# A change to a kernel

A Trainium2 kernel in raw Bass. Each change is traced through the code before it is run; then its result is given, and at the end why.

## The inputs

From the reference program:

~~~python
kernel_name = 'mk_gnn_resnorm_d1_gnn_r32_950bf6'
~~~

The reference program's inputs, by name, type and shape:

~~~text
x: float32 [50000, 128]
src: int32 [50000]
dst: int32 [50000]
edge_attr_3: float32 [50000, 3]
edge_weight: float32 [50000]
L0_gnn_W_up0: float32 [32, 32]
L0_gnn_W_up1: float32 [32, 32]
L0_gnn_mlp_w0: float32 [8, 64]
L0_gnn_mlp_b0: float32 [64]
L0_gnn_mlp_w1: float32 [64, 64]
L0_gnn_mlp_b1: float32 [64]
L0_gnn_mlp_w2: float32 [64, 128]
L0_gnn_mlp_b2: float32 [128]
L0_gnn_W_out0: float32 [64, 32]
L0_gnn_W_out1: float32 [64, 32]
~~~

## The kernel

This version passes the check below. Parts that the changes do not touch are left out, as marked.

~~~python
from contextlib import ExitStack
import concourse.bass as bass
from concourse import mybir
from concourse.alu_op_type import AluOpType as ALU
F32 = mybir.dt.float32
I32 = mybir.dt.int32
ACT = mybir.ActivationFunctionType
AX_X = mybir.AxisListType.X
P = 128
N = 50000
E = 50000
D = 128
MUL = 32
NB = 8
HID = 64
AVG = 16.0
EPS = 1e-5
G = 4
ROWE = G * P
UNITS = -(-E // ROWE)
FULL = E // ROWE
TILES = UNITS * G
PAIRS = UNITS // 2
LAG = 4
STATS_AFTER = 4
NORM_AFTER = STATS_AFTER + 1
RATE = 2 / 3
PRE = 7
DENSE_FROM = 3
SPARE = 3 * P
MIDW = 9 * MUL
ROWS = 13
CHUNK = P * ROWS
CHUNKS = N // CHUNK
REST = N - CHUNKS * CHUNK
PIECE = 2500
PIECES = N // PIECE
ROUNDS = 3
SSTEPS = 5 + 3 * ROUNDS
RSQRT_BITS = float(0x5f3759df)
assert UNITS % 2 == 0 and LAG % 2 == 0 and UNITS <= P and FULL == UNITS - 1 and FULL >= 96
assert CHUNKS % 2 == 0 and N % PIECE == 0 and REST <= P
def bass_gnn(nc, x, src, dst, edge_vec, edge_len, W_up0, W_up1, w0, b0, w1, b1, w2, b2, W_out0, W_out1, out):
    acc = nc.dram_tensor("acc", (N + SPARE, D), F32, kind="Internal").ap()
    ctx = ExitStack()
    with ctx:
        def sb(name, shape, dt=F32):
            return ctx.enter_context(nc.sbuf_tensor(name, shape, dt))
        def psum(name, shape):
            return ctx.enter_context(nc.psum_tensor(name, shape, F32))
        def sem(name):
            return ctx.enter_context(nc.semaphore(name))
        ident = sb("ident", [P, P])
        backward = sb("backward", [P, P])
        earlier = sb("earlier", [P, P])
        dump_row = sb("dump_row", [P, 2], I32)
        dump_rowf = sb("dump_rowf", [P, 2])
        zeros = sb("zeros", [P, SPARE // P, D])
        centers = sb("centers", [P, NB])
        up_raw = sb("up_raw", [P, D])
        up = sb("up", [P, D])
        mlp0 = sb("mlp0", [G * NB, 2, 2 * HID])
        mlp1 = sb("mlp1", [2 * HID, 2 * HID])
        mlp2 = sb("mlp2", [2 * HID, 2, D])
        start = sb("start", [HID, 2])
        bias0 = sb("bias0", [2 * HID, 1])
        bias1 = sb("bias1", [2 * HID, 1])
        bias2 = sb("bias2", [P, D])
        out_raw = sb("out_raw", [P, 2, 2 * MUL])
        outw = sb("outw", [P, 2, 2 * MUL])
        src_raw = sb("src_raw", [UNITS, G, P], I32)
        dst_raw = sb("dst_raw", [UNITS, G, P], I32)
# ... lines 73 to 83 left out
        pieces = sb("pieces", [1, UNITS])
# ... lines 85 to 87 left out
        scatter_orders = sb("scatter_orders", [1, UNITS], I32)
# ... lines 89 to 97 left out
        gap_all = sb("gap_all", [P, UNITS, G])
        index = sb("index", [P, UNITS + LAG, 2, G], I32)
        vec_all = sb("vec_all", [P, TILES, 3])
        vec_sq = sb("vec_sq", [P, TILES, 3])
        norm = sb("norm", [P, TILES])
        len_all = sb("len_all", [P, TILES])
        len_clip = sb("len_clip", [P, TILES])
        basis_all = sb("basis_all", [P, TILES, NB])
        index_now = sb("index_now", [P, 2, 2, G], I32)
        sender = sb("sender", [P, 2, G, D])
        basis = sb("basis", [P, 2, G * NB])
        dst_now = sb("dst_now", [P, 2, G])
        basisT = sb("basisT", [G * NB, 2, P])
        senderT = sb("senderT", [P, 2, G * P])
        hid0 = sb("hid0", [2 * HID, 2, 2 * P])
        hid1 = sb("hid1", [2 * HID, 2, 2 * P])
        same = sb("same", [P, 2, G, P])
# ... lines 115 to 142 left out
        cleared = sem("cleared")
        consts = sem("consts")
        loaded = sem("loaded")
        edges_in = sem("edges_in")
        edges_f32 = sem("edges_f32")
        tile_ends = sem("tile_ends")
        planes = sem("planes")
        ends_ps = sem("ends_ps")
        act_planes = sem("act_planes")
        acc_init = sem("acc_init")
        spare_rows = sem("spare_rows")
        table_step = sem("table_step")
        tables = sem("tables")
        dve_pre = sem("dve_pre")
        act_pre = sem("act_pre")
        dump_ready = sem("dump_ready")
        prepared = sem("prepared")
        spans_ready = sem("spans_ready")
        weights = sem("weights")
        zeroed = sem("zeroed")
        index_in = sem("index_in")
        pool_staged = sem("pool_staged")
        pool_passed = sem("pool_passed")
        gathered = [sem(f"gathered{b}") for b in range(2)]
# ... lines 167 to 198 left out
        WEIGHT_DMAS = 1 + 3 + G + 2 + 2 + 4 + 1 + 4
        SPANS = [(0, 4 * G), (4 * G, TILES)]
        def load_edges(engine, arrays):
            for to, v, w in arrays:
                flat = v if w == 1 else v.rearrange("e c -> (e c)")
                rows = to[:, :, :].rearrange("r q p -> r (q p)") if w == 1 else to[:, :, :, :].rearrange("r q p c -> r (q p c)")
                engine.dma_start(rows[0:96, :], flat[0:96 * ROWE * w].rearrange("(r e) -> r e", r=96)
                                 ).then_inc(edges_in, 16)
            engine.wait_ge(cleared, 4)
            for to, v, w in arrays:
                flat = v if w == 1 else v.rearrange("e c -> (e c)")
                rows = to[:, :, :].rearrange("r q p -> r (q p)") if w == 1 else to[:, :, :, :].rearrange("r q p c -> r (q p c)")
                for r0, r1 in ((96, FULL), (FULL, UNITS)):
                    n = (min(E, r1 * ROWE) - r0 * ROWE) * w
                    engine.dma_start(rows[r0:r1, 0:n // (r1 - r0)],
                                     flat[r0 * ROWE * w:r0 * ROWE * w + n].rearrange("(r e) -> r e", r=r1 - r0)
                                     ).then_inc(edges_in, 16)
        def column(v):
            return v.rearrange("(k a) -> k a", a=1)
        def wide(a, axis, n):
            a = a.unsqueeze(axis)
            shape = list(a.shape)
            shape[axis] = n
            return a.broadcast_to(shape)
        def turns(a, w):
            return a.rearrange("p (j w) (q r) -> p w q j r", w=2, r=2)[:, w]
        def row_tiles(a, w):
            return a[:, 2 * w:2 * w + 2, 0:UNITS].rearrange("p q (j r) -> p q j r", r=2)
        @block.sync
        def _(sp):
            load_edges(sp, [(dst_raw, dst, 1), (vec_raw, edge_vec, 3)])
            sp.wait_ge(zeroed, 1)
            sp.dma_start(acc[N:N + SPARE, :].rearrange("(p k) d -> p k d", p=P), zeros[:, :, :]).then_inc(spare_rows, 16)
            for k in range(PIECES):
                if k >= 1:
                    sp.wait_ge(acc_init, 16 * k)
                rows = slice(N - (k + 1) * PIECE, N - k * PIECE)
                to, of = (a[rows, :].rearrange("n d -> (n d)").rearrange("(p f) -> p f", p=P) for a in (acc, x))
                sp.dma_start(to, of).then_inc(acc_init, 16)
            sp.wait_ge(acc_init, 16 * PIECES)
            sp.wait_ge(tables, 1)
            def load(h, b):
                c = 2 * h + b
                sp.wait_ge(stats_ready, c + 1)
                sp.wait_ge(normed_ready, c + 1)
                sp.dma_start(total[:, bass.ds(2 * (h % 2) + b, 1), :, :].rearrange("p b r d -> p (b r d)"),
                             acc[bass.ds(N - CHUNK - c * CHUNK, CHUNK), :].rearrange("(p r) d -> p (r d)", p=P)
                             ).then_inc(total_in[b], 16)
            def landed(j):
                for b in range(2):
                    for i in range(2, G):
                        sp.wait_ge(scattered[b][i], 16 * j + 16)
            def store(h, b):
                c = 2 * h + b
                sp.wait_ge(normed_ready, c + 5)
                sp.dma_start(out[bass.ds(N - CHUNK - c * CHUNK, CHUNK), :].rearrange("(p r) d -> p (r d)", p=P),
                             normed[:, b, :, :].rearrange("p r d -> p (r d)")).then_inc(stored[b], 16)
            def orders_of(at):
                order = sp.value_load(dense_orders[0:1, bass.ds(at, 1)], min_val=0, max_val=2 * CHUNKS - 2)
                return [(order // 4, b, (order // 2 if b else order) % 2) for b in range(2)]
            def pair(j, stores=True):
                if stores:
                    for h, b, now in orders_of(j + 1):
                        with sp.If(now):
                            store(h, b)
                for h, b, now in orders_of(j + NORM_AFTER):
                    with sp.If(now):
                        landed(j)
                        load(h, b)
            with sp.Fori(0, PAIRS - 1) as j:
                pair(j)
            pair(PAIRS - 1, stores=False)
            landed(PAIRS - 1)
            done = sp.value_load(done_count[0:1, 0:1], min_val=0, max_val=CHUNKS - 1)
            with sp.If(done % 2):
                load(done // 2, 1)
            with sp.If(CHUNKS - 1 - done):
                with sp.Fori((done + 1) // 2, CHUNKS // 2) as h:
                    for b in range(2):
                        load(h, b)
            sp.wait_ge(stats_ready, CHUNKS + 1)
            sp.wait_ge(normed_ready, CHUNKS + 1)
            sp.dma_start(total[0:REST, CHUNKS % 4, 0, :], acc[0:REST, :]).then_inc(total_in[0], 16)
            for b in range(2):
                sp.wait_ge(stored[b], 16 * (CHUNKS // 2 + 2 - b))
        @block.gpsimd
        def _(pool):
            pool.memset(src_raw[96:UNITS, :, :], 0).then_inc(cleared, 1)
            pool.iota(dst_raw[96:UNITS, :, :], [[0, G], [1, P]], base=N + 2 * P, channel_multiplier=0).then_inc(cleared, 1)
            pool.memset(len_raw[96:UNITS, :, :], 0.0).then_inc(cleared, 1)
            pool.memset(vec_raw[96:UNITS, :, :, :], 0.0).then_inc(cleared, 1)
            pool.wait_ge(cleared, 4)
            pool.iota(dump_row[:, :], [[P, 2]], base=N, channel_multiplier=1).then_inc(cleared, 1)
            for a in (up_raw[:, :], mlp0[:, :, :], mlp1[:, :], mlp2[:, :, :]):
                pool.memset(a, 0.0)
            pool.memset(out_raw[:, :, :], 0.0).then_inc(consts, 1)
            for k in range(NB):
                pool.memset(centers[:, k:k + 1], k / (NB - 1))
            pool.memset(ident[:, :], 0.0)
            pool.memset(backward[:, :], 0.0)
            pool.iota(by_index[:, :], [[1, PAIRS]], base=0, channel_multiplier=0,
                      allow_small_or_imprecise_dtypes=True)
            pool.memset(final[:, :], 0.0)
            pool.memset(dense_orders[:, :], 0)
            pool.memset(meet[:, :], 0.0)
            for a in least:
                pool.memset(a[:, :], float(N))
            pool.memset(earlier[:, :], 1.0).then_inc(consts, 1)
            pool.wait_ge(consts, 2)
            pool.affine_select(out=ident[:, :], in_=ident[:, :], compare_op=ALU.not_equal, fill=1.0,
                               base=0, pattern=[[-1, P]], channel_multiplier=1).then_inc(consts, 1)
            pool.affine_select(out=backward[:, :], in_=backward[:, :], compare_op=ALU.not_equal, fill=1.0,
                               base=1 - UNITS, pattern=[[1, P]], channel_multiplier=1).then_inc(consts, 1)
            pool.affine_select(out=earlier[:, :], in_=earlier[:, :], compare_op=ALU.is_gt, fill=0.0,
                               base=0, pattern=[[-1, P]], channel_multiplier=1).then_inc(consts, 1)
            def stage(s, b, gathers=True, scatters=True, reused=True):
                if reused:
                    pool.wait_ge(gathered[b], 8 * G * ((min(s, UNITS) if isinstance(s, int) else s) - b))
                if scatters:
                    pool.wait_ge(rows_ready, s - LAG + 1)
                first, last = (0 if gathers else 1), (2 if scatters else 1)
                pool.tensor_copy(index_now[:, b, first:last, :], index[:, bass.ds(s, 1), first:last, :]
                                 .rearrange("p s a i -> p (s a) i")).then_inc(pool_staged, 1)
            def step(s, b, gathers=True, scatters=True, reused=True, loop=True, following=None):
                v, c = s - LAG, (b + LAG) % 2
                if scatters:
                    order = pool.value_load(scatter_orders[0:1, bass.ds(v, 1)], min_val=0, max_val=4 * PIECES)
                    pool.wait_ge(acc_init, 16 * (order // 4) + 16)
                    meets = [order % 2] + (G - 1) * [(order // 2) % 2]
                pool.wait_ge(pool_staged, s + 1)
                if gathers and reused:
                    pool.wait_ge(senderT_ps, s - 1)
                if scatters:
                    pool.wait_ge(msg_ready, v + 1)
                pool.sem_inc(pool_passed, 1)
                for i in range(G):
                    if gathers:
                        pool.indirect_dma_start(sender[:, b, i, :], None, x,
                                                bass.IndirectOffsetOnAxis(ap=index_now[:, b, 0, i:i + 1], axis=0)
                                                ).then_inc(gathered[b], 16)
                    if scatters:
                        if i >= 1:
                            before = scattered[c][i - 1], 8 * (v - c) + 16
                        else:
                            before = scattered[1 - c][G - 1], 8 * (v - c) + 16 * c
                        if i >= 2:
                            pool.wait_ge(scattered[c][i - 2], 8 * (v - c) + 16)
                        elif loop:
                            pool.wait_ge(scattered[1 - c][G - 2 + i], 8 * (v - c) + 16 * c)
                        if loop:
                            pool.wait_ge(before[0], before[1] - 16 + 16 * meets[i])
                        elif i >= 1 or s > LAG:
                            pool.wait_ge(*before)
                        pool.sem_inc(pool_passed, 1)
                        pool.indirect_dma_start(acc, bass.IndirectOffsetOnAxis(ap=index_now[:, b, 1, i:i + 1], axis=0),
                                                msg[:, c, i, :], None, compute_op=ALU.add
                                                ).then_inc(scattered[c][i], 16)
                    if i == 1 and following is not None:
                        stage(s + 1, 1 - b, **following)
# ... lines 358 to 373 left out
        def _(pe):
            pe.wait_ge(consts, 5)
            pe.wait_ge(edges_f32, 1)
            pe.wait_ge(edges_in, 16 * 12)
# ... lines 378 to 381 left out
            for c, to in enumerate(ps_vec):
                for q in range(G):
                    mm = pe.transpose(to[:, q, 0:UNITS], vec_raw[:, q, :, c], backward[0:UNITS, 0:UNITS])
                mm.then_inc(planes, 1)
            pe.wait_ge(tile_ends, 2)
            for a, to in ((low_raw, ps_low), (high_raw, ps_high)):
                for q in range(G):
                    mm = pe.transpose(to[0:1, q, 0:UNITS], a[:, q:q + 1], backward[0:UNITS, 0:UNITS])
                mm.then_inc(ends_ps, 1)
            pe.wait_ge(weights, 5)
            pe.wait_ge(act_planes, 4)
            pe.wait_ge(prepared, 3)
            pe.wait_ge(index_in, 1)
            pe.wait_ge(loaded, 16 * WEIGHT_DMAS)
            def turn(u, k):
                b = k % 2
                pe.wait_ge(basis_staged, u + 1)
                if k >= 1:
                    pe.wait_ge(hid1_ready, u)
                pe.transpose(ps_hid[0:G * NB, 2, :], basis[:, b, :], ident[:, :]).then_inc(basisT_ps, 1)
                if k >= 1:
                    pe.wait_ge(same_ready, u)
# ... lines 404 to 418 left out
            def hidden1(u, k):
                pe.wait_ge(hid0_ready, u + 1)
                pe.matmul(ps_hid[:, 2:4, :], mlp1[:, :], hid0[:, k % 2, :], start=True, stop=True
                          ).then_inc(hid1_ps, 1)
# ... lines 423 to 448 left out
            def project_out(v, k):
# ... lines 450 to 458 left out
                mm.then_inc(msg_ps, 1)
            def unit(u, k, following=True, tail=False):
                if not tail:
                    hidden0(u, k)
                    project_up(u, k)
                if k >= 1:
                    sums(u - 1, k - 1, 0)
                if not tail:
                    hidden1(u, k)
                if k >= 1:
                    sums(u - 1, k - 1, 1)
                if not tail:
                    radial(u, k)
                if following and not tail:
                    turn(u + 1, k + 1)
                if k >= 1:
                    project_out(u - 1, k - 1)
# ... lines 476 to 478 left out
            with pe.Fori(1, PAIRS - 1) as j:
                for k in range(2):
                    unit(2 * j + k, 4 + k)
            unit(UNITS - 2, UNITS - 2)
            unit(UNITS - 1, UNITS - 1, following=False)
            unit(UNITS, UNITS, tail=True)
        @block.scalar
        def _(act):
            load_edges(act, [(src_raw, src, 1), (len_raw, edge_len, 1)])
            act.wait_ge(consts, 1)
            act.dma_start(up_raw[0:MUL, 0:MUL], W_up0).then_inc(loaded, 16)
            for c in range(3):
                rows = up_raw[MUL + c:MUL + c + 3 * (MUL - 1) + 1:3, MUL * (c + 1):MUL * (c + 2)]
                act.dma_start(rows, W_up1).then_inc(loaded, 16)
            for i in range(G):
                act.dma_start(mlp0[NB * i:NB * (i + 1), i // 2, HID * (i % 2):HID * (i % 2 + 1)], w0
                             ).then_inc(loaded, 16)
            for s in range(2):
                half = slice(HID * s, HID * (s + 1))
                act.dma_start(mlp1[half, half], w1).then_inc(loaded, 16)
                act.dma_start(mlp2[half, s, :], w2).then_inc(loaded, 16)
                act.dma_start(bias0[half, :], column(b0)).then_inc(loaded, 16)
                act.dma_start(bias1[half, :], column(b1)).then_inc(loaded, 16)
            act.dma_start(bias2[:, :], b2.partition_broadcast(P)).then_inc(loaded, 16)
            for b in range(2):
                act.dma_start(start[:, b:b + 1], column(b0)).then_inc(stored[b], 16)
            for h in range(2):
                for k in range(2):
                    w = W_out0 if h == 0 and k == 0 else W_out1
                    act.dma_start(out_raw[2 * MUL * k:2 * MUL * (k + 1), h, MUL * k:MUL * (k + 1)], w
                                 ).then_inc(loaded, 16)
            len_units = len_all[:, :].rearrange("p (v i) -> p v i", i=G)
            vec_units = vec_all[:, :, :].rearrange("p (v i) c -> p v i c", i=G)
            for k, (a, to) in enumerate([(ps_len, len_units)] + [(ps_vec[c], vec_units[:, :, :, c]) for c in range(3)]):
                act.wait_ge(planes, 3 + k)
                for w in range(2):
                    mm = act.copy(turns(to, w), row_tiles(a, w))
                mm.then_inc(act_planes, 1)
            def prepare(n):
                t0, t1 = SPANS[n]
                act.wait_ge(dve_pre, PRE * n + 2)
                act.activation(basis_all[:, t0:t1, :], basis_all[:, t0:t1, :], ACT.Square, scale=float(NB - 1)
                               ).then_inc(act_pre, 1)
                act.wait_ge(act_pre, 3 * n + 1)
                act.activation(basis_all[:, t0:t1, :], basis_all[:, t0:t1, :], ACT.Exp, scale=-0.5
                               ).then_inc(act_pre, 1)
                act.wait_ge(dve_pre, PRE * n + 5)
                act.activation(norm[:, t0:t1], norm[:, t0:t1], ACT.Sqrt).then_inc(act_pre, 1)
            prepare(0)
            act.wait_ge(loaded, 16 * WEIGHT_DMAS)
            act.mul(up[:, :], up_raw[:, :], MUL ** -0.5).then_inc(weights, 1)
            by = 1.0 / (AVG * (2 * MUL) ** 0.5)
            for k in range(4):
                for h in range(2):
                    rows = slice(MUL * k, MUL * (k + 1))
                    y = 3 ** 0.5 if k == 2 or (k == 0 and h == 1) else 1.0
                    mm = act.mul(outw[rows, h, :], out_raw[rows, h, :], by * y)
                mm.then_inc(weights, 1)
            def stage(u, k):
                b = k % 2
# ... lines 539 to 545 left out
            def msg_out(v, k):
                b = k % 2
                act.wait_ge(msg_ps, v + 1)
                if k >= 2:
                    for i in range(2, G):
                        act.wait_ge(scattered[b][i], 8 * (v - b))
                act.copy(msg[:, b, :, 0:MUL], ps_msg[:, :, 0:MUL])
                act.copy(msg[:, b, :, MUL:D].rearrange("p i (k c) -> p i c k", c=3),
                         ps_msg[:, :, MUL:D].rearrange("p i (c k) -> p i c k", c=3)).then_inc(msg_ready, 1)
            def turned(u, k, stage_next=True):
                b = k % 2
                act.wait_ge(basisT_ps, u + 1)
                act.copy(basisT[:, b, :], ps_hid[0:G * NB, 2, :]).then_inc(basisT_ready, 1)
                act.wait_ge(senderT_ps, u + 1)
                act.copy(senderT[:, b, :], ps_sT[:, :]).then_inc(senderT_ready, 1)
                if stage_next:
                    stage(u + 2, k)
            def unit(u, k, tail=False):
                b = k % 2
                if not tail:
                    act.wait_ge(hid0_ps, u + 1)
                    act.activation(hid0[:, b, :], ps_hid[:, 0:2, :].rearrange("p q e -> p (q e)"), ACT.Silu,
                                   bias=bias0[:, :]).then_inc(hid0_ready, 1)
                if k >= 1:
                    sums_out(u - 1, k - 1, 0)
                if not tail:
                    act.wait_ge(hid1_ps, u + 1)
                    act.activation(hid1[:, b, :], ps_hid[:, 2:4, :].rearrange("p q e -> p (q e)"), ACT.Silu,
                                   bias=bias1[:, :]).then_inc(hid1_ready, 1)
                if k >= 1:
                    sums_out(u - 1, k - 1, 1)
                if not tail and not (isinstance(u, int) and u + 1 >= UNITS):
                    turned(u + 1, k + 1, stage_next=not isinstance(u, int) or u + 3 < UNITS)
                if k >= 1:
                    msg_out(u - 1, k - 1)
            act.wait_ge(prepared, 4)
            act.wait_ge(spans_ready, 2)
            act.sem_inc(stats_ready, 2)
            act.sem_inc(normed_ready, 4)
            def normalise(h, b, part, rows=ROWS, parts=P, store=False):
                c = 2 * h + b
                if part == 0:
                    act.wait_ge(shift_ready, c + 1)
                    act.wait_ge(stored[b], 16 * h + 16)
                quarter = bass.ds(2 * (h % 2) + b, 1)
                half = (rows + 1) // 2
                for r in (range(half, rows) if part else range(half)):
                    mm = act.activation(normed[0:parts, b, r, :],
                                        total[0:parts, quarter, r, :].rearrange("p b d -> p (b d)"), ACT.Identity,
                                        scale=rstd[0:parts, b, r:r + 1], bias=shift[0:parts, b, r:r + 1])
                if part == 0 and rows > 1:
                    return
                mm.then_inc(normed_ready, 1)
                if not store:
                    return
                act.wait_ge(normed_ready, c + 5)
                if parts == P:
                    to = out[bass.ds(N - CHUNK - c * CHUNK, CHUNK), :].rearrange("(p r) d -> p (r d)", p=P)
                    act.dma_start(to, normed[:, b, :, :].rearrange("p r d -> p (r d)")).then_inc(stored[b], 16)
                else:
                    act.dma_start(out[0:parts, :], normed[0:parts, b, 0, :]).then_inc(stored[b], 16)
            def pair(j, k):
                order = act.value_load(dense_orders[0:1, bass.ds(j, 1)], min_val=0, max_val=2 * CHUNKS - 2)
                for part in range(2):
                    unit(2 * j + part, k + part)
                    for b in range(2):
                        with act.If((order // 2 if b else order) % 2):
                            normalise(order // 4, b, part)
            stage(0, 0)
            stage(1, 1)
            turned(0, 0)
            unit(0, 0)
            prepare(1)
            act.wait_ge(spans_ready, 4)
            unit(1, 1)
            act.wait_ge(tables, 1)
            with act.Fori(1, PAIRS - 2) as j:
                pair(j, 4)
            for j in range(PAIRS - 2, PAIRS):
                pair(j, 2 * j)
            unit(UNITS, UNITS, tail=True)
            done = act.value_load(done_count[0:1, 2:3], min_val=0, max_val=CHUNKS - 1)
            with act.If(done % 2):
                for part in range(2):
                    normalise(done // 2, 1, part, store=True)
# ... lines 631 to 637 left out
        def _(dve):
# ... lines 639 to 642 left out
            dve.wait_ge(edges_f32, 1)
            dve.tensor_reduce(low_raw[:, :], dst_rawf[:, :, :], AX_X, ALU.min).then_inc(tile_ends, 1)
            dve.tensor_reduce(high_raw[:, :], dst_rawf[:, :, :], AX_X, ALU.max).then_inc(tile_ends, 1)
            dve.wait_ge(planes, 1)
            for w in range(2):
# ... lines 648 to 663 left out
            dve.tensor_tensor(gap_all[:, :, :].rearrange("p v (h r) -> p (v h) r", r=2),
                              wide(dump_rowf[:, :], 1, TILES // 2),
                              dst_all[:, :, :].rearrange("p v (h r) -> p (v h) r", r=2), ALU.subtract
                              ).then_inc(prepared, 1)
            def prepare(n):
                t0, t1 = SPANS[n]
                tiles, first = slice(t0, t1), PRE * n
                dve.tensor_scalar(len_clip[:, tiles], len_all[:, tiles], 0.0, 1.0, ALU.max, ALU.min
                                  ).then_inc(dve_pre, 1)
                dve.wait_ge(dve_pre, first + 1)
                dve.tensor_tensor(basis_all[:, tiles, :], wide(len_clip[:, tiles], 2, NB),
                                  wide(centers[:, :], 1, t1 - t0), ALU.subtract).then_inc(dve_pre, 1)
                dve.tensor_scalar(len_all[:, tiles], len_all[:, tiles], 1.0, NB ** 0.5, ALU.is_le, ALU.mult
                                  ).then_inc(dve_pre, 1)
                dve.tensor_tensor(vec_sq[:, tiles, :], vec_all[:, tiles, :], vec_all[:, tiles, :], ALU.mult
                                  ).then_inc(dve_pre, 1)
                dve.wait_ge(dve_pre, first + 4)
                dve.tensor_reduce(norm[:, tiles], vec_sq[:, tiles, :], AX_X, ALU.add).then_inc(dve_pre, 1)
                dve.wait_ge(act_pre, 3 * n + 2)
                dve.tensor_tensor(basis_all[:, tiles, :], basis_all[:, tiles, :], wide(len_all[:, tiles], 2, NB),
                                  ALU.mult).then_inc(spans_ready, 1)
                dve.wait_ge(act_pre, 3 * n + 3)
                dve.tensor_scalar(norm[:, tiles], norm[:, tiles], 1e-12, None, ALU.add).then_inc(dve_pre, 1)
                dve.wait_ge(dve_pre, first + 6)
                dve.reciprocal(norm[:, tiles], norm[:, tiles]).then_inc(dve_pre, 1)
                dve.wait_ge(dve_pre, first + 7)
                dve.tensor_tensor(vec_all[:, tiles, :], vec_all[:, tiles, :], wide(norm[:, tiles], 2, 3), ALU.mult
                                  ).then_inc(spans_ready, 1)
            dve.wait_ge(act_planes, 4)
            prepare(0)
            dve.wait_ge(spans_ready, 2)
            dve.wait_ge(loaded, 16 * WEIGHT_DMAS)
            def equal_receivers(u, k):
                b = k % 2
                dst_col = dst_all[:, bass.ds(u, 1), :].rearrange("p v i -> p (v i)")
                dve.wait_ge(dst_ps, u + 1)
                if k >= 2:
                    dve.wait_ge(sum_ps[1], u - 1)
                dve.tensor_tensor(same[:, b, :, :], ps_dst[:, :, :], wide(dst_col, 2, P), ALU.is_equal
                                  ).then_inc(same_ready, 1)
                dve.wait_ge(same_ready, u + 1)
                for i in range(G):
                    mm = dve.tensor_tensor_reduce(junk[:, b, i, :], same[:, b, i, :], earlier[:, :], 1.0, 0.0,
                                                  ALU.mult, ALU.add, count[:, b, i:i + 1])
                mm.then_inc(counted, 1)
            def receiver_rows(u, k, step):
                b = k % 2
                if step == 0:
                    dve.wait_ge(counted, u + 1)
                    dve.scalar_tensor_tensor(out=rowf[:, b, :], in0=count[:, b, :], scalar=1.0,
                                             in1=gap_all[:, bass.ds(u, 1), :].rearrange("p v i -> p (v i)"),
                                             op0=ALU.min, op1=ALU.mult).then_inc(rowf_ready, 1)
                else:
                    dve.wait_ge(rowf_ready, u + 1)
                    dve.tensor_tensor(index[:, bass.ds(u + LAG, 1), 1, :].rearrange("p s i -> p (s i)"),
                                      rowf[:, b, :], dst_all[:, bass.ds(u, 1), :].rearrange("p v i -> p (v i)"),
                                      ALU.add).then_inc(rows_ready, 1)
            def products(u, k):
                b = k % 2
# ... lines 723 to 727 left out
                dve.wait_ge(wts_ps, u + 1)
                dve.tensor_tensor(w, ps_wts[:, :, :], wide(bias2[:, :], 1, G), ALU.add).then_inc(wts_ready, 1)
                dve.wait_ge(up_ps, u + 1)
                dve.tensor_tensor(pj, v, wide(y, 3, MUL), ALU.mult).then_inc(dve_step, 1)
                receiver_rows(u, k, 0)
                dve.wait_ge(wts_ready, u + 1)
# ... lines 734 to 744 left out
                dve.tensor_tensor(md[:, :, MUL:2 * MUL], w[:, :, 3 * MUL:D], dot[:, b, :, :], ALU.mult
                                  ).then_inc(mid_ready, 1)
            def unit(u, k, following=True):
                products(u, k)
                if following:
                    equal_receivers(u + 1, k + 1)
            def make_orders():
                steps = [0]
                def link(ins):
                    steps[0] += 1
                    ins.then_inc(table_step, 1)
                    dve.wait_ge(table_step, steps[0])
                lo, hi = (a[:, :, :].rearrange("p v i -> p (v i)") for a in (low, high))
                by_unit = meet[:, :].rearrange("p (v i) -> p v i", i=G)
                link(dve.tensor_tensor(meet[:, 1:TILES], hi[:, 0:TILES - 1], lo[:, 1:TILES], ALU.is_ge))
                link(dve.tensor_tensor(meet_too[:, 1:TILES], hi[:, 1:TILES], lo[:, 0:TILES - 1], ALU.is_ge))
                link(dve.tensor_tensor(meet[:, 1:TILES], meet[:, 1:TILES], meet_too[:, 1:TILES], ALU.mult))
                link(dve.tensor_reduce(meet_unit[:, :], by_unit[:, :, 1:G], AX_X, ALU.max))
                link(dve.tensor_reduce(pieces[:, :], high[:, :, :], AX_X, ALU.max))
                link(dve.tensor_scalar(piece_int[:, :], pieces[:, :], -(PIECE - 1) / 2, 1.0 / PIECE, ALU.add, ALU.mult))
                link(dve.tensor_copy(pieces[:, :], piece_int[:, :]))
                link(dve.tensor_scalar(pieces[:, :], pieces[:, :], float(PIECES - 1), 4.0, ALU.min, ALU.mult))
                link(dve.scalar_tensor_tensor(out=orders[:, :], in0=meet_unit[:, :], scalar=2.0, in1=pieces[:, :],
                                              op0=ALU.mult, op1=ALU.add))
                link(dve.tensor_tensor(scatter_orders[:, :], orders[:, :], by_unit[:, :, 0], ALU.add))
                link(dve.tensor_reduce(least[0][:, 0:UNITS], low[:, :, :], AX_X, ALU.min))
                link(dve.tensor_copy(least[1][:, 0:UNITS], least[0][:, 1:UNITS + 1]))
                now, reach = 1, 1
                link(dve.tensor_scalar(least[0][:, 0:UNITS], least[1][:, 0:UNITS], float(N), None, ALU.min))
                now = 0
                while reach < UNITS:
                    link(dve.tensor_tensor(least[1 - now][:, 0:UNITS], least[now][:, 0:UNITS],
                                           least[now][:, reach:UNITS + reach], ALU.min))
                    now, reach = 1 - now, 2 * reach
                by_pair = least[now][:, 0:UNITS].rearrange("p (j b) -> p j b", b=2)[:, :, 1]
                link(dve.tensor_scalar(final_int[:, :], by_pair, -(CHUNK - 1) / 2, 1.0 / CHUNK, ALU.add, ALU.mult))
                link(dve.tensor_copy(rising[:, :], final_int[:, :]))
                link(dve.tensor_scalar(rising[:, :], rising[:, :], float(CHUNKS - 1), None, ALU.min))
                link(dve.memset(rising[:, 0:DENSE_FROM], 0.0))
                link(dve.scalar_tensor_tensor(out=least[0][:, P:P + PAIRS], in0=by_index[:, :], scalar=-RATE,
                                              in1=rising[:, :], op0=ALU.mult, op1=ALU.add))
                now, reach = 0, 1
                while reach < PAIRS:
                    link(dve.tensor_tensor(least[1 - now][:, P:P + PAIRS], least[now][:, P:P + PAIRS],
                                           least[now][:, P - reach:P + PAIRS - reach], ALU.min))
                    now, reach = 1 - now, 2 * reach
                link(dve.scalar_tensor_tensor(out=least[now][:, P:P + PAIRS], in0=by_index[:, :], scalar=RATE,
                                              in1=least[now][:, P:P + PAIRS], op0=ALU.mult, op1=ALU.add))
                link(dve.tensor_scalar(final_int[:, :], least[now][:, P:P + PAIRS], -0.4, None, ALU.add))
                link(dve.tensor_copy(final[:, 1:1 + PAIRS], final_int[:, :]))
                for k, after in enumerate((0, STATS_AFTER, NORM_AFTER)):
                    dve.tensor_copy(done_count[:, k:k + 1], final[:, PAIRS - after:PAIRS - after + 1])
                link(dve.tensor_tensor(fresh[:, :], final[:, 1:1 + PAIRS], final[:, 0:PAIRS], ALU.subtract))
                link(dve.tensor_scalar(rising[:, :], final[:, 1:1 + PAIRS], -1.0, 0.0, ALU.add, ALU.max))
                link(dve.tensor_scalar(final_int[:, :], rising[:, :], -0.5, 0.5, ALU.add, ALU.mult))
                link(dve.tensor_copy(half_chunk[:, :], final_int[:, :]))
                link(dve.scalar_tensor_tensor(out=rising[:, :], in0=half_chunk[:, :], scalar=-2.0, in1=rising[:, :],
                                              op0=ALU.mult, op1=ALU.add))
                link(dve.scalar_tensor_tensor(out=fresh[:, :], in0=rising[:, :], scalar=1.0, in1=fresh[:, :],
                                              op0=ALU.add, op1=ALU.mult))
                dve.scalar_tensor_tensor(out=dense_orders[:, NORM_AFTER:NORM_AFTER + PAIRS], in0=half_chunk[:, :],
                                         scalar=4.0, in1=fresh[:, :], op0=ALU.mult, op1=ALU.add).then_inc(tables, 1)
                dve.wait_ge(tables, 1)
            def moments(h, b, rows=ROWS, parts=P):
                c = 2 * h + b
                quarter = bass.ds(2 * (h % 2) + b, 1)
# ... lines 811 to 813 left out
                mm.then_inc(stats_ready, 1)
            def statistics(h, b, rows=ROWS, parts=P):
                c = 2 * h + b
                st = stats[0:parts, 0:rows, :]
# ... lines 818 to 823 left out
                dve.tensor_tensor(vr, st[:, :, 2], st[:, :, 5], ALU.add)
                dve.tensor_tensor(hg, st[:, :, 1], st[:, :, 4], ALU.subtract).then_inc(stat_step, 1)
                dve.wait_ge(stat_step, step + 1)
                dve.scalar_tensor_tensor(out=gs, in0=hg, scalar=0.25, in1=hg, op0=ALU.mult, op1=ALU.mult)
                dve.tensor_scalar(vr, vr, 1.0 / D, EPS, ALU.mult, ALU.add).then_inc(stat_step, 1)
                dve.wait_ge(stat_step, step + 2)
                dve.tensor_tensor(vr, vr, gs, ALU.add).then_inc(stat_step, 1)
                dve.wait_ge(stat_step, step + 3)
                dve.tensor_scalar(bt, vr.bitcast(I32), 1, None, ALU.logical_shift_right).then_inc(stat_step, 1)
                dve.wait_ge(stat_step, step + 4)
                dve.wait_ge(normed_ready, c + 3)
                dve.tensor_scalar(rs.bitcast(I32), bt, -1.0, RSQRT_BITS, ALU.mult, ALU.add).then_inc(stat_step, 1)
                for k in range(ROUNDS):
                    dve.wait_ge(stat_step, step + 5 + 3 * k)
# ... lines 838 to 847 left out
            def pair(j, k, last=False):
                order = dve.value_load(dense_orders[0:1, bass.ds(j + NORM_AFTER - STATS_AFTER, 1)], min_val=0,
                                       max_val=2 * CHUNKS - 2)
                for part in range(2):
                    unit(2 * j + part, k + part, following=part == 0 or not last)
                    for b in range(2):
                        with dve.If((order // 2 if b else order) % 2):
                            (statistics if part else moments)(order // 4, b)
            equal_receivers(0, 0)
            unit(0, 0)
            prepare(1)
            dve.wait_ge(spans_ready, 4)
            unit(1, 1)
            make_orders()
            with dve.Fori(1, PAIRS - 1) as j:
                pair(j, 4)
            pair(PAIRS - 1, UNITS - 2, last=True)
            done = dve.value_load(done_count[0:1, 1:2], min_val=0, max_val=CHUNKS - 1)
            with dve.If(done % 2):
                moments(done // 2, 1)
                statistics(done // 2, 1)
            with dve.If(CHUNKS - 1 - done):
                with dve.Fori((done + 1) // 2, CHUNKS // 2) as h:
                    for b in range(2):
# ... lines 872 to 875 left out
_INS = ['x', 'src', 'dst', 'edge_attr_3', 'edge_weight', 'L0_gnn_W_up0', 'L0_gnn_W_up1', 'L0_gnn_mlp_w0',
        'L0_gnn_mlp_b0', 'L0_gnn_mlp_w1', 'L0_gnn_mlp_b1', 'L0_gnn_mlp_w2', 'L0_gnn_mlp_b2', 'L0_gnn_W_out0',
        'L0_gnn_W_out1']
def kernel(**inputs):
# ... lines 880 to 885 left out
    for name in _INS:
        a = _np.ascontiguousarray(inputs[name])
        arrays[f"in_{name}_dram"] = a
        args.append(nc.dram_tensor(f"in_{name}_dram", a.shape, _mybir.dt.from_np(a.dtype), kind="ExternalInput").ap())
    args.append(nc.dram_tensor("out_0_dram", (N, D), F32, kind="ExternalOutput").ap())
# ... lines 891 to 894 left out
~~~

## The check

Each version is built for the chip and then run in the instruction-level simulator with its race detector on. The run must end, and the outputs must be finite and agree with the reference within bounds. A version can fail by a data race, a semaphore race, a deadlock, NaN or inf, wrong values, a read of memory that it has not written, or a refusal by the build. The simulator fills memory that was never written with NaN and refuses most reads of bytes that still belong to an earlier tile. The race detector takes semaphore waits and drains, with what follows from them, as order. Queue order serves between TensorE's matmuls and transposes, except in the row-tile case below; on another engine it does not order a compute instruction's write after an earlier compute instruction's read, whatever the distance. It also counts as data races, when nothing orders them, two engines on one PSUM bank and 32-partition quadrant, reads included; two matmuls from different row tiles of one tiling mode into one bank and quadrant; and two Pool instructions in which different Q7 cores both read or both write the same 16 partitions, the cores being counted from each operand's start partition. A wait on an engine's compute instruction covers its earlier compute instructions. Most reads of SBUF or PSUM bytes last written under another tensor's name are refused, padding included.

## Change 1, to the kernel above

~~~diff
--- before.py
+++ after.py
@@ -25,6 +25,8 @@
 STATS_AFTER = 4
 NORM_AFTER = STATS_AFTER + 1
 RATE = 2 / 3
+PIECES_FAST = 10
+FAR = 100.0
 PRE = 7
 DENSE_FROM = 3
 SPARE = 3 * P
@@ -39,7 +41,7 @@
 SSTEPS = 5 + 3 * ROUNDS
 RSQRT_BITS = float(0x5f3759df)
 assert UNITS % 2 == 0 and LAG % 2 == 0 and UNITS <= P and FULL == UNITS - 1 and FULL >= 96
-assert CHUNKS % 2 == 0 and N % PIECE == 0 and REST <= P
+assert NORM_AFTER >= STATS_AFTER + 1 and NORM_AFTER >= 2 and CHUNKS % 2 == 0 and PIECES % 2 == 0 and N % PIECE == 0 and REST <= P
 def bass_gnn(nc, x, src, dst, edge_vec, edge_len, W_up0, W_up1, w0, b0, w1, b1, w2, b2, W_out0, W_out1, out):
     acc = nc.dram_tensor("acc", (N + SPARE, D), F32, kind="Internal").ap()
     ctx = ExitStack()
@@ -56,9 +58,10 @@
         dump_row = sb("dump_row", [P, 2], I32)
         dump_rowf = sb("dump_rowf", [P, 2])
         zeros = sb("zeros", [P, SPARE // P, D])
-        centers = sb("centers", [P, NB])
+        minus_k = sb("minus_k", [P, NB])
         up_raw = sb("up_raw", [P, D])
         up = sb("up", [P, D])
+        mlp0_raw = sb("mlp0_raw", [G * NB, 2, 2 * HID])
         mlp0 = sb("mlp0", [G * NB, 2, 2 * HID])
         mlp1 = sb("mlp1", [2 * HID, 2 * HID])
         mlp2 = sb("mlp2", [2 * HID, 2, D])
@@ -101,6 +104,7 @@
         vec_sq = sb("vec_sq", [P, TILES, 3])
         norm = sb("norm", [P, TILES])
         len_all = sb("len_all", [P, TILES])
+        beyond = sb("beyond", [P, TILES])
         len_clip = sb("len_clip", [P, TILES])
         basis_all = sb("basis_all", [P, TILES, NB])
         index_now = sb("index_now", [P, 2, 2, G], I32)
@@ -149,7 +153,7 @@
         planes = sem("planes")
         ends_ps = sem("ends_ps")
         act_planes = sem("act_planes")
-        acc_init = sem("acc_init")
+        acc_init = [sem(f"acc_init{b}") for b in range(2)]
         spare_rows = sem("spare_rows")
         table_step = sem("table_step")
         tables = sem("tables")
@@ -157,7 +161,7 @@
         act_pre = sem("act_pre")
         dump_ready = sem("dump_ready")
         prepared = sem("prepared")
-        spans_ready = sem("spans_ready")
+        directions_ready = sem("directions_ready")
         weights = sem("weights")
         zeroed = sem("zeroed")
         index_in = sem("index_in")
@@ -229,13 +233,35 @@
             load_edges(sp, [(dst_raw, dst, 1), (vec_raw, edge_vec, 3)])
             sp.wait_ge(zeroed, 1)
             sp.dma_start(acc[N:N + SPARE, :].rearrange("(p k) d -> p k d", p=P), zeros[:, :, :]).then_inc(spare_rows, 16)
+            sp.wait_ge(consts, 1)
+            sp.dma_start(up_raw[0:MUL, 0:MUL], W_up0).then_inc(loaded, 16)
+            for c in range(3):
+                rows = up_raw[MUL + c:MUL + c + 3 * (MUL - 1) + 1:3, MUL * (c + 1):MUL * (c + 2)]
+                sp.dma_start(rows, W_up1).then_inc(loaded, 16)
+            for i in range(G):
+                sp.dma_start(mlp0_raw[NB * i:NB * (i + 1), i // 2, HID * (i % 2):HID * (i % 2 + 1)], w0
+                             ).then_inc(loaded, 16)
+            for s in range(2):
+                half = slice(HID * s, HID * (s + 1))
+                sp.dma_start(mlp1[half, half], w1).then_inc(loaded, 16)
+                sp.dma_start(mlp2[half, s, :], w2).then_inc(loaded, 16)
+                sp.dma_start(bias0[half, :], column(b0)).then_inc(loaded, 16)
+                sp.dma_start(bias1[half, :], column(b1)).then_inc(loaded, 16)
+            sp.dma_start(bias2[:, :], b2.partition_broadcast(P)).then_inc(loaded, 16)
+            for h in range(2):
+                for k in range(2):
+                    w = W_out0 if h == 0 and k == 0 else W_out1
+                    sp.dma_start(out_raw[2 * MUL * k:2 * MUL * (k + 1), h, MUL * k:MUL * (k + 1)], w
+                                 ).then_inc(loaded, 16)
             for k in range(PIECES):
-                if k >= 1:
-                    sp.wait_ge(acc_init, 16 * k)
+                ahead = 2 if k < PIECES_FAST else 1
+                if k >= ahead:
+                    sp.wait_ge(acc_init[(k - ahead) % 2], 16 * ((k - ahead) // 2 + 1))
                 rows = slice(N - (k + 1) * PIECE, N - k * PIECE)
                 to, of = (a[rows, :].rearrange("n d -> (n d)").rearrange("(p f) -> p f", p=P) for a in (acc, x))
-                sp.dma_start(to, of).then_inc(acc_init, 16)
-            sp.wait_ge(acc_init, 16 * PIECES)
+                sp.dma_start(to, of).then_inc(acc_init[k % 2], 16)
+            for b in range(2):
+                sp.wait_ge(acc_init[b], 16 * (PIECES // 2))
             sp.wait_ge(tables, 1)
             def load(h, b):
                 c = 2 * h + b
@@ -289,11 +315,11 @@
             pool.memset(vec_raw[96:UNITS, :, :, :], 0.0).then_inc(cleared, 1)
             pool.wait_ge(cleared, 4)
             pool.iota(dump_row[:, :], [[P, 2]], base=N, channel_multiplier=1).then_inc(cleared, 1)
-            for a in (up_raw[:, :], mlp0[:, :, :], mlp1[:, :], mlp2[:, :, :]):
+            for a in (up_raw[:, :], mlp0_raw[:, :, :], mlp1[:, :], mlp2[:, :, :]):
                 pool.memset(a, 0.0)
             pool.memset(out_raw[:, :, :], 0.0).then_inc(consts, 1)
             for k in range(NB):
-                pool.memset(centers[:, k:k + 1], k / (NB - 1))
+                pool.memset(minus_k[:, k:k + 1], float(-k))
             pool.memset(ident[:, :], 0.0)
             pool.memset(backward[:, :], 0.0)
             pool.iota(by_index[:, :], [[1, PAIRS]], base=0, channel_multiplier=0,
@@ -322,8 +348,9 @@
             def step(s, b, gathers=True, scatters=True, reused=True, loop=True, following=None):
                 v, c = s - LAG, (b + LAG) % 2
                 if scatters:
-                    order = pool.value_load(scatter_orders[0:1, bass.ds(v, 1)], min_val=0, max_val=4 * PIECES)
-                    pool.wait_ge(acc_init, 16 * (order // 4) + 16)
+                    order = pool.value_load(scatter_orders[0:1, bass.ds(v, 1)], min_val=4, max_val=4 * PIECES - 1)
+                    pool.wait_ge(acc_init[0], 16 * (order // 8) + 16)
+                    pool.wait_ge(acc_init[1], 16 * ((order + 4) // 8))
                     meets = [order % 2] + (G - 1) * [(order // 2) % 2]
                 pool.wait_ge(pool_staged, s + 1)
                 if gathers and reused:
@@ -388,7 +415,7 @@
                 for q in range(G):
                     mm = pe.transpose(to[0:1, q, 0:UNITS], a[:, q:q + 1], backward[0:UNITS, 0:UNITS])
                 mm.then_inc(ends_ps, 1)
-            pe.wait_ge(weights, 5)
+            pe.wait_ge(weights, 6)
             pe.wait_ge(act_planes, 4)
             pe.wait_ge(prepared, 3)
             pe.wait_ge(index_in, 1)
@@ -485,28 +512,8 @@
         @block.scalar
         def _(act):
             load_edges(act, [(src_raw, src, 1), (len_raw, edge_len, 1)])
-            act.wait_ge(consts, 1)
-            act.dma_start(up_raw[0:MUL, 0:MUL], W_up0).then_inc(loaded, 16)
-            for c in range(3):
-                rows = up_raw[MUL + c:MUL + c + 3 * (MUL - 1) + 1:3, MUL * (c + 1):MUL * (c + 2)]
-                act.dma_start(rows, W_up1).then_inc(loaded, 16)
-            for i in range(G):
-                act.dma_start(mlp0[NB * i:NB * (i + 1), i // 2, HID * (i % 2):HID * (i % 2 + 1)], w0
-                             ).then_inc(loaded, 16)
-            for s in range(2):
-                half = slice(HID * s, HID * (s + 1))
-                act.dma_start(mlp1[half, half], w1).then_inc(loaded, 16)
-                act.dma_start(mlp2[half, s, :], w2).then_inc(loaded, 16)
-                act.dma_start(bias0[half, :], column(b0)).then_inc(loaded, 16)
-                act.dma_start(bias1[half, :], column(b1)).then_inc(loaded, 16)
-            act.dma_start(bias2[:, :], b2.partition_broadcast(P)).then_inc(loaded, 16)
             for b in range(2):
                 act.dma_start(start[:, b:b + 1], column(b0)).then_inc(stored[b], 16)
-            for h in range(2):
-                for k in range(2):
-                    w = W_out0 if h == 0 and k == 0 else W_out1
-                    act.dma_start(out_raw[2 * MUL * k:2 * MUL * (k + 1), h, MUL * k:MUL * (k + 1)], w
-                                 ).then_inc(loaded, 16)
             len_units = len_all[:, :].rearrange("p (v i) -> p v i", i=G)
             vec_units = vec_all[:, :, :].rearrange("p (v i) c -> p v i c", i=G)
             for k, (a, to) in enumerate([(ps_len, len_units)] + [(ps_vec[c], vec_units[:, :, :, c]) for c in range(3)]):
@@ -516,9 +523,11 @@
                 mm.then_inc(act_planes, 1)
             def prepare(n):
                 t0, t1 = SPANS[n]
-                act.wait_ge(dve_pre, PRE * n + 2)
-                act.activation(basis_all[:, t0:t1, :], basis_all[:, t0:t1, :], ACT.Square, scale=float(NB - 1)
-                               ).then_inc(act_pre, 1)
+                act.wait_ge(dve_pre, PRE * n + 3)
+                for k in range(NB):
+                    mm = act.activation(basis_all[:, t0:t1, k], len_clip[:, t0:t1], ACT.Square, scale=float(NB - 1),
+                                        bias=minus_k[:, k:k + 1])
+                mm.then_inc(act_pre, 1)
                 act.wait_ge(act_pre, 3 * n + 1)
                 act.activation(basis_all[:, t0:t1, :], basis_all[:, t0:t1, :], ACT.Exp, scale=-0.5
                                ).then_inc(act_pre, 1)
@@ -527,6 +536,7 @@
             prepare(0)
             act.wait_ge(loaded, 16 * WEIGHT_DMAS)
             act.mul(up[:, :], up_raw[:, :], MUL ** -0.5).then_inc(weights, 1)
+            act.mul(mlp0[:, :, :], mlp0_raw[:, :, :], NB ** 0.5).then_inc(weights, 1)
             by = 1.0 / (AVG * (2 * MUL) ** 0.5)
             for k in range(4):
                 for h in range(2):
@@ -579,7 +589,7 @@
                 if k >= 1:
                     msg_out(u - 1, k - 1)
             act.wait_ge(prepared, 4)
-            act.wait_ge(spans_ready, 2)
+            act.wait_ge(act_pre, 2)
             act.sem_inc(stats_ready, 2)
             act.sem_inc(normed_ready, 4)
             def normalise(h, b, part, rows=ROWS, parts=P, store=False):
@@ -616,10 +626,11 @@
             turned(0, 0)
             unit(0, 0)
             prepare(1)
-            act.wait_ge(spans_ready, 4)
-            unit(1, 1)
+            act.wait_ge(act_pre, 5)
+            for u in range(1, 4):
+                unit(u, u)
             act.wait_ge(tables, 1)
-            with act.Fori(1, PAIRS - 2) as j:
+            with act.Fori(2, PAIRS - 2) as j:
                 pair(j, 4)
             for j in range(PAIRS - 2, PAIRS):
                 pair(j, 2 * j)
@@ -670,28 +681,29 @@
                 tiles, first = slice(t0, t1), PRE * n
                 dve.tensor_scalar(len_clip[:, tiles], len_all[:, tiles], 0.0, 1.0, ALU.max, ALU.min
                                   ).then_inc(dve_pre, 1)
-                dve.wait_ge(dve_pre, first + 1)
-                dve.tensor_tensor(basis_all[:, tiles, :], wide(len_clip[:, tiles], 2, NB),
-                                  wide(centers[:, :], 1, t1 - t0), ALU.subtract).then_inc(dve_pre, 1)
-                dve.tensor_scalar(len_all[:, tiles], len_all[:, tiles], 1.0, NB ** 0.5, ALU.is_le, ALU.mult
+                dve.tensor_scalar(beyond[:, tiles], len_all[:, tiles], 1.0, FAR, ALU.is_gt, ALU.mult
+                                  ).then_inc(dve_pre, 1)
+                dve.wait_ge(dve_pre, first + 2)
+                dve.tensor_tensor(len_clip[:, tiles], len_clip[:, tiles], beyond[:, tiles], ALU.add
                                   ).then_inc(dve_pre, 1)
                 dve.tensor_tensor(vec_sq[:, tiles, :], vec_all[:, tiles, :], vec_all[:, tiles, :], ALU.mult
                                   ).then_inc(dve_pre, 1)
                 dve.wait_ge(dve_pre, first + 4)
                 dve.tensor_reduce(norm[:, tiles], vec_sq[:, tiles, :], AX_X, ALU.add).then_inc(dve_pre, 1)
-                dve.wait_ge(act_pre, 3 * n + 2)
-                dve.tensor_tensor(basis_all[:, tiles, :], basis_all[:, tiles, :], wide(len_all[:, tiles], 2, NB),
-                                  ALU.mult).then_inc(spans_ready, 1)
+            def directions(n):
+                t0, t1 = SPANS[n]
+                tiles, first = slice(t0, t1), PRE * n
                 dve.wait_ge(act_pre, 3 * n + 3)
                 dve.tensor_scalar(norm[:, tiles], norm[:, tiles], 1e-12, None, ALU.add).then_inc(dve_pre, 1)
                 dve.wait_ge(dve_pre, first + 6)
                 dve.reciprocal(norm[:, tiles], norm[:, tiles]).then_inc(dve_pre, 1)
                 dve.wait_ge(dve_pre, first + 7)
                 dve.tensor_tensor(vec_all[:, tiles, :], vec_all[:, tiles, :], wide(norm[:, tiles], 2, 3), ALU.mult
-                                  ).then_inc(spans_ready, 1)
+                                  ).then_inc(directions_ready, 1)
+                dve.wait_ge(directions_ready, n + 1)
             dve.wait_ge(act_planes, 4)
             prepare(0)
-            dve.wait_ge(spans_ready, 2)
+            directions(0)
             dve.wait_ge(loaded, 16 * WEIGHT_DMAS)
             def equal_receivers(u, k):
                 b = k % 2
@@ -763,7 +775,8 @@
                 link(dve.tensor_reduce(pieces[:, :], high[:, :, :], AX_X, ALU.max))
                 link(dve.tensor_scalar(piece_int[:, :], pieces[:, :], -(PIECE - 1) / 2, 1.0 / PIECE, ALU.add, ALU.mult))
                 link(dve.tensor_copy(pieces[:, :], piece_int[:, :]))
-                link(dve.tensor_scalar(pieces[:, :], pieces[:, :], float(PIECES - 1), 4.0, ALU.min, ALU.mult))
+                link(dve.tensor_scalar(pieces[:, :], pieces[:, :], 1.0, float(PIECES - 1), ALU.max, ALU.min))
+                link(dve.tensor_scalar(pieces[:, :], pieces[:, :], 4.0, None, ALU.mult))
                 link(dve.scalar_tensor_tensor(out=orders[:, :], in0=meet_unit[:, :], scalar=2.0, in1=pieces[:, :],
                                               op0=ALU.mult, op1=ALU.add))
                 link(dve.tensor_tensor(scatter_orders[:, :], orders[:, :], by_unit[:, :, 0], ALU.add))
@@ -856,10 +869,12 @@
             equal_receivers(0, 0)
             unit(0, 0)
             prepare(1)
-            dve.wait_ge(spans_ready, 4)
             unit(1, 1)
             make_orders()
-            with dve.Fori(1, PAIRS - 1) as j:
+            unit(2, 2)
+            directions(1)
+            unit(3, 3)
+            with dve.Fori(2, PAIRS - 1) as j:
                 pair(j, 4)
             pair(PAIRS - 1, UNITS - 2, last=True)
             done = dve.value_load(done_count[0:1, 1:2], min_val=0, max_val=CHUNKS - 1)
~~~

### Trace

1. Hunks in order.
- Constants `PIECES_FAST = 10`, `FAR = 100.0`; a wider assert.
- `centers` becomes `minus_k`; new `mlp0_raw` and `beyond`.
- `acc_init` becomes two semaphores; `spans_ready` becomes `directions_ready`.
- sync: the weight loads move here; the piece loop runs two ahead for k < 10, then one ahead.
- gpsimd: memsets target `mlp0_raw` and `minus_k`; `step` waits on both `acc_init` semaphores.
- tensor: `weights` wait goes from 5 to 6.
- scalar: the weight loads and their `consts` wait go; Square reads `len_clip` with a bias per k; `mlp0` is scaled; units 1 to 3 are peeled; the loop starts at 2.
- vector: `prepare` is split with `directions`; `pieces` is clamped from below; units 2 and 3 are peeled.

2. Weight loads. `sp.wait_ge(consts, 1)` follows the Pool memsets of `up_raw`, `mlp0_raw`, `mlp1`, `mlp2`, `out_raw`. The count is 4 + 4 + 8 + 1 + 4 = 21, and `WEIGHT_DMAS` is 1+3+4+2+2+4+1+4 = 21. Only sync now increments `loaded`, and every wait takes the full 336. The loads now stand behind `sp.wait_ge(zeroed, 1)`. The increment of `zeroed` is in left-out lines, so whether it could itself need `loaded` cannot be read; no printed line suggests it.

3. Does scalar read `minus_k` before Pool wrote it, its `consts` wait being gone? Scalar waits on `planes` 3 to 6 first; TensorE increments `planes` after `pe.wait_ge(consts, 5)`, and Pool's memsets of `minus_k` precede the second `consts` increment. That chain orders the read. The `start` DMAs write a buffer with no memset, so they need no `consts`.

4. Piece loop by hand, PIECES = 20.
- k=0 and k=1 issue without a wait.
- k=2 waits `acc_init[0]` ≥ 16, so k=0 is done. k=3 waits `acc_init[1]` ≥ 16.
- k=8 waits `acc_init[0]` ≥ 16*(6//2+1) = 64, so 0, 2, 4, 6 are done.
- k=9 waits `acc_init[1]` ≥ 64, so 1, 3, 5, 7 are done.
- k=10 has `ahead` = 1: it waits `acc_init[9 % 2]` = `acc_init[1]` ≥ 16*(9//2+1) = 80, so k=9 is done.
- k=11 waits `acc_init[0]` ≥ 16*(10//2+1) = 96, so 0 to 10 even are done.
- k=19 waits `acc_init[0]` ≥ 160. The final waits are 160 each.
Question: before k=10 adds to `acc_init[0]`, is k=8, the earlier user of that semaphore, known complete? k=9 waited only for k=7, and k=10 only for k=9. Nothing waits for k=8 before k=10 issues.

5. Does k=9's completion imply k=8's? Both are issued from sync. The Trainium skill's page "DMA: Bandwidth & Descriptors" states that completion is not FIFO per issuing engine, and that two DMAs in flight sharing one semaphore let a wait pass on the later one's early increments. So 8 and 10 can be in flight on `acc_init[0]` together, both adding above 64.

6. Does anyone wait for a level in that window? Pool: `pool.wait_ge(acc_init[0], 16 * (order // 8) + 16)`. With piece p = order // 4:
- p=1 (order 4 to 7): [0] ≥ 16, [1] ≥ 16*(8//8) = 16; right.
- p=8 (order 32 to 35): [0] ≥ 80, [1] ≥ 16*(36//8) = 64.
- p=9 (order 36 to 39): [0] ≥ 80, [1] ≥ 80.
- p=10: [0] ≥ 96, safe, since k=12 issues only after 96 through k=11.
- p=19 (76 to 79): 160 and 160.
The level 80 means "0, 2, 4, 6, 8 landed", but 64 plus increments of k=10 meets it as well. Units 0 to 97 run through the receiver rows over 20 pieces, as the table from `high` gives it, so about five units per piece; some unit with p=8 or 9 is expected. That wait can be met by different increments. The scatter-add behind it then could touch rows that k=8 still writes, so a data race follows from the semaphore race. In the old code each piece waited for its predecessor on one semaphore, so no such window stood there.

7. Elsewhere in the same change: k=11 on `acc_init[1]` follows k=10, which waited for k=9; k=12 follows k=11, which waited for 10. Only the switch at k=10 has the hole.

8. `pieces` clamp: max with 1, min with 19, then times 4; adding at most 3 gives 4 to 79, inside `min_val=4, max_val=4 * PIECES - 1`. Waiting for one more piece when p was 0 is only stricter.

9. `dve_pre` levels: `prepare(0)` gives 1 to 5, `directions(0)` gives 6 and 7, `prepare(1)` gives 8 to 12, `directions(1)` 13 and 14. Scalar waits 3 and 10 (in-place add done), then 5 and 12 (`norm` reduced). The in-place `len_clip` add waits `first + 2`. `act_pre` levels 1 to 3 and 4 to 6; `directions(n)` waits 3 and 6, and `act.wait_ge(act_pre, 5)` covers the Exp before unit(1) leads through `turned(2)` to stage(4), the first unit of the second span. No cycle: scalar's `prepare(1)` needs only vector's `prepare(1)`, which stands before vector's unit(1).

10. `vec_all` second span (units from 4) is normalised after vector unit(2) and before unit(3); `dve.wait_ge(directions_ready, n + 1)` orders it ahead of unit 4. `products` is partly left out, but its index is u.

11. Arithmetic: beyond length 1 the clip becomes 101, and Square then Exp of about -250000 gives 0, replacing the mask. The factor NB**0.5 moves into `mlp0`, which is linear in the basis. `weights` rises by 1 + 1 + 4 = 6, matching TensorE's wait. Bias is a [128,1] operand, which ScalarE accepts.

12. Peeled units: scalar skips `normalise` for j=1; `dense_orders` is zero below index 5, so nothing is lost. Vector at j=1 would read index 2, also zero. With k=2 and 3 the parity equals that of u, and `msg_out(2, 2)` waits for 16 as with k=4.

13. Weighing: values, counts and first writes close on printed lines. What stands is the switch from two ahead to one ahead: pieces 8 and 10 both increment `acc_init[0]` without order, while Pool's wait for 80 sits between them. The forecast is a report of a semaphore race on `acc_init0`, with the data race on `acc` as its consequence. The doubt left is whether the detector sees this pair when the initialisation is far ahead of Pool.

Verdict before the run: it fails with a semaphore race (chance of passing: 32 in 100).

### Result

The version passed the check.

## Why change 1 passed

A near version failed with a semaphore race:

~~~text
SemaphoreRace: SP (I-86) waits for semaphore $109 acc_init >= 16, which can be met by SP (I-83) (incremented it to 16) and also by SP (I-84) (incremented it to 32): on hardware the wait may pass after either.
~~~

From that version to this one (the hunks that bear on the fault; one other is left out):

~~~diff
--- before.py
+++ after.py
@@ -154,5 +154,5 @@
         ends_ps = sem("ends_ps")
         act_planes = sem("act_planes")
-        acc_init = sem("acc_init")
+        acc_init = [sem(f"acc_init{b}") for b in range(2)]
         spare_rows = sem("spare_rows")
         table_step = sem("table_step")
@@ -257,9 +257,10 @@
                 ahead = 2 if k < PIECES_FAST else 1
                 if k >= ahead:
-                    sp.wait_ge(acc_init, 16 * (k - ahead + 1))
+                    sp.wait_ge(acc_init[(k - ahead) % 2], 16 * ((k - ahead) // 2 + 1))
                 rows = slice(N - (k + 1) * PIECE, N - k * PIECE)
                 to, of = (a[rows, :].rearrange("n d -> (n d)").rearrange("(p f) -> p f", p=P) for a in (acc, x))
-                sp.dma_start(to, of).then_inc(acc_init, 16)
-            sp.wait_ge(acc_init, 16 * PIECES)
+                sp.dma_start(to, of).then_inc(acc_init[k % 2], 16)
+            for b in range(2):
+                sp.wait_ge(acc_init[b], 16 * (PIECES // 2))
             sp.wait_ge(tables, 1)
             def load(h, b):
@@ -348,6 +349,7 @@
                 v, c = s - LAG, (b + LAG) % 2
                 if scatters:
-                    order = pool.value_load(scatter_orders[0:1, bass.ds(v, 1)], min_val=0, max_val=4 * PIECES)
-                    pool.wait_ge(acc_init, 16 * (order // 4) + 16)
+                    order = pool.value_load(scatter_orders[0:1, bass.ds(v, 1)], min_val=4, max_val=4 * PIECES - 1)
+                    pool.wait_ge(acc_init[0], 16 * (order // 8) + 16)
+                    pool.wait_ge(acc_init[1], 16 * ((order + 4) // 8))
                     meets = [order % 2] + (G - 1) * [(order // 2) % 2]
                 pool.wait_ge(pool_staged, s + 1)
@@ -774,5 +776,6 @@
                 link(dve.tensor_scalar(piece_int[:, :], pieces[:, :], -(PIECE - 1) / 2, 1.0 / PIECE, ALU.add, ALU.mult))
                 link(dve.tensor_copy(pieces[:, :], piece_int[:, :]))
-                link(dve.tensor_scalar(pieces[:, :], pieces[:, :], float(PIECES - 1), 4.0, ALU.min, ALU.mult))
+                link(dve.tensor_scalar(pieces[:, :], pieces[:, :], 1.0, float(PIECES - 1), ALU.max, ALU.min))
+                link(dve.tensor_scalar(pieces[:, :], pieces[:, :], 4.0, None, ALU.mult))
                 link(dve.scalar_tensor_tensor(out=orders[:, :], in0=meet_unit[:, :], scalar=2.0, in1=pieces[:, :],
                                               op0=ALU.mult, op1=ALU.add))
~~~

The risk is two unfinished `acc` copies adding to one semaphore. The near version let `k=1` issue beside `k=0`, both on `acc_init`. Its wait for 16 before `k=2` could be met by I-83 or I-84, likely those two copies; the message calls this a race. By the DMA page it is real on a chip, since early engine completions of the second copy can fill the count.

Here `then_inc(acc_init[k % 2], 16)` separates neighbours, and `sp.wait_ge(acc_init[(k - ahead) % 2], 16 * ((k - ahead) // 2 + 1))` makes `k` wait for `k-2` through `k=9`.

The one seam is `k=10`, which waits only for `k=9` (`acc_init[1]` at 80). Every piece has the same shape, so by the page pieces 8 and 9 use the same engines, from one SP queue. Each increment is a strongly ordered write that lands after every earlier write of its engine. The full 80 therefore implies piece 8 has landed. No message shows how the detector ordered these DMAs.

Pool's levels match: `p=8` asks 80 and 64, `p=9` asks 80 and 80. The clamp to at least 1 agrees with `min_val=4`. The chip itself was not run.

The trace in hindsight. Step 5 went wrong. It asked whether the completion of `k=9` implies that of `k=8` and answered from the sentence that completion is not FIFO per issuing engine. That sentence's example is a later DMA on one engine after an earlier one on 16.

Here every copy uses `rearrange("(p f) -> p f", p=P)` over `PIECE` rows, so the engine sets are equal. The same passage says that an increment lands only after every earlier write from that engine. Those two printed facts order 8 before 9, and `k=10` waits for 9. The step assumed the engine sets did not matter.

Step 4's "Nothing waits for k=8" overlooked this indirect order. Step 6 computed Pool's levels rightly, but its claim that increments of `k=10` can stand in for piece 8 falls with step 5, and so does the data race. Step 7's "hole" and the ranking in step 13 fall too. The 21 loads of step 2, the 6 for `weights` of step 11 and the `dve_pre` levels of step 9 hold on recount.

To carry over. When DMAs alternate between two semaphores and the run-ahead shrinks, check at the seam whether the copy waited for was issued later on the same queue with the same shape, both on all 16 engines: its full count then covers the earlier copy. Two neighbouring copies in flight on one semaphore have no such cover for an intermediate count.
